# A change to a kernel

A Trainium2 kernel in raw Bass. Each change is traced through the code before it is run; then its result is given, and at the end why.

## The inputs

From the reference program:

~~~python
kernel_name = 'mk_gnn_resnorm_d1_gnn_r8_827ac8'
_drawn_inputs = setup_inputs
def setup_inputs(seed: int=0):
    np.random.seed(seed)
    _w = jnp.asarray
    def _rec_inputs():
        import jax
        import jax.numpy as jnp
        _gk = jax.random.key(seed)
        x = -0.000202 + 1 * jax.random.normal(jax.random.fold_in(_gk, 1), (12500, 64), jnp.float32)
        src = jax.random.randint(jax.random.fold_in(_gk, 2), (200000,), 0, 12500, jnp.int32)
        dst = jnp.minimum((12500 * jax.random.uniform(jax.random.fold_in(_gk, 3), (200000,)) ** 2.0).astype(jnp.int32), 99999)
        _o = jnp.argsort(dst, stable=True)
        src = src[_o]
        dst = dst[_o]
        edge_attr_41 = -0.000138925 + 0.999911 * jax.random.normal(jax.random.fold_in(_gk, 12), (200000, 41), jnp.float32)
        return (x, src, dst, edge_attr_41)
    x, src, dst, edge_attr_41 = _rec_inputs()
    def _L0_gnn_setup():
        import jax, jax.numpy as jnp
        import numpy as np
        N_NODES = 12500
        N_EDGES = 150000
        NODE_F = 64
        EDGE_F = 41
        EPS = 1e-05
        def _bn(x, gamma, beta):
            m = x.mean(axis=0)
            v = x.var(axis=0)
            return gamma * (x - m) * jax.lax.rsqrt(v + EPS) + beta
        key = jax.random.key(seed)
        ks = jax.random.split(key, 12)
        cat = 2 * NODE_F + EDGE_F
        return {'node_feats': jax.random.normal(ks[0], (N_NODES, NODE_F), dtype=jnp.float32), 'edge_feats': jax.random.normal(ks[1], (N_EDGES, EDGE_F), dtype=jnp.float32), 'src': jax.random.randint(ks[2], (N_EDGES,), 0, N_NODES, dtype=jnp.int32), 'dst': jax.random.randint(ks[3], (N_EDGES,), 0, N_NODES, dtype=jnp.int32), 'W1': jax.random.normal(ks[4], (NODE_F, cat), dtype=jnp.float32) / np.sqrt(cat), 'b1': jnp.zeros((NODE_F,), dtype=jnp.float32), 'W2': jax.random.normal(ks[5], (NODE_F, cat), dtype=jnp.float32) / np.sqrt(cat), 'b2': jnp.zeros((NODE_F,), dtype=jnp.float32), 'g1': jnp.ones((NODE_F,), dtype=jnp.float32), 'bt1': jnp.zeros((NODE_F,), dtype=jnp.float32), 'g2': jnp.ones((NODE_F,), dtype=jnp.float32), 'bt2': jnp.zeros((NODE_F,), dtype=jnp.float32), 'g3': jnp.ones((NODE_F,), dtype=jnp.float32), 'bt3': jnp.zeros((NODE_F,), dtype=jnp.float32)}
    _L0_gnn_all = _L0_gnn_setup()
    _L0_gnn_in = {k: v for k, v in _L0_gnn_all.items() if k in ('W1', 'b1', 'W2', 'b2', 'g1', 'bt1', 'g2', 'bt2', 'g3', 'bt3')}
    del _L0_gnn_all
    return {'x': x, 'src': src, 'dst': dst, 'edge_attr_41': edge_attr_41, 'L0_gnn_W1': _L0_gnn_in['W1'], 'L0_gnn_b1': _L0_gnn_in['b1'], 'L0_gnn_W2': _L0_gnn_in['W2'], 'L0_gnn_b2': _L0_gnn_in['b2'], 'L0_gnn_g1': _L0_gnn_in['g1'], 'L0_gnn_bt1': _L0_gnn_in['bt1'], 'L0_gnn_g2': _L0_gnn_in['g2'], 'L0_gnn_bt2': _L0_gnn_in['bt2'], 'L0_gnn_g3': _L0_gnn_in['g3'], 'L0_gnn_bt3': _L0_gnn_in['bt3']}
def setup_inputs(seed=0):
    import zlib
    import numpy as np
    out = dict(_drawn_inputs(seed))
    spreads = {'L0_gnn_b1': (0.0, 2.0),
     'L0_gnn_b2': (0.0, 0.1),
     'L0_gnn_g1': (1.0, 0.6),
     'L0_gnn_bt1': (0.0, 0.8),
     'L0_gnn_g2': (1.0, 0.6),
     'L0_gnn_bt2': (0.0, 2.0),
     'L0_gnn_g3': (1.0, 0.2),
     'L0_gnn_bt3': (0.0, 0.1)}
    factors = {}
    for name, (base, spread) in spreads.items():
        noise = np.random.default_rng([zlib.crc32(name.encode()), seed]).standard_normal(out[name].shape)
        drawn = base * np.exp(spread * noise) if base else spread * noise
        out[name] = jnp.asarray(drawn.astype(out[name].dtype))
    for name, factor in factors.items():
        out[name] = (out[name] * factor).astype(out[name].dtype)
    return out
~~~

## The kernel

This version passes the check below. Parts that the changes do not touch are left out, as marked.

~~~python
import numpy as np
import concourse.bass as bass
from concourse import mybir
from contextlib import ExitStack
F32 = mybir.dt.float32
I32 = mybir.dt.int32
ALU = mybir.AluOpType
ACT = mybir.ActivationFunctionType
AX = mybir.AxisListType
N_NODES, N_EDGES, F, EDGE_F = 12500, 200000, 64, 41
EPS = 1e-5
P = 128
HALF = 512
TILES = HALF // P
GROUPS = N_EDGES // (2 * HALF)
CHUNK = 3
CHUNKS = GROUPS // CHUNK
T_HALF = (N_EDGES - GROUPS * 2 * HALF) // 2
T_P = 80
T_TILES = T_HALF // T_P
HALVES = 2 * GROUPS + 2
# ... lines 22 to 24 left out
N_PAD = NODE_TILES * P
WIN = 84
# ... lines 27 to 38 left out
        self.half, self.tile, self.tiles = half, tile, half // tile
FULL, RAGGED = Halves(HALF, P), Halves(T_HALF, T_P)
def after(eng, sem, count):
    if isinstance(count, int) and count <= 0:
        return
    eng.wait_ge(sem, count)
def rounds(eng, total, slots, body):
    for s in range(slots):
        body(s, s, 0)
    turns = total // slots
    with eng.Fori(1, turns) as i:
        for s in range(slots):
            body(i * slots + s, s, i)
    for s in range(total - turns * slots):
        body(turns * slots + s, s, turns)
class Item:
    def __init__(self, c, slot, turn):
        self.c, self.slot, self.turn = c, slot, turn
        ragged = isinstance(c, int) and c == CHUNKS
        self.size, self.groups = (RAGGED, 1) if ragged else (FULL, CHUNK)
    def cols(self, buf):
        return buf[:] if self.size is FULL else buf[:, 0, 0:self.size.half]
def pipeline(eng, slots, lag, body):
    def step(t, s, turn):
        def back(k):
            c = t - k
            if isinstance(c, int) and not 0 <= c <= CHUNKS:
                return None
            return Item(c, (s - k) % slots, turn + (s - k) // slots)
        body(back)
# ... lines 69 to 76 left out
def build(nc, xt, x_nodes, src_t, src_r, dst_t, dst_r, dst_h, dst_hr, e_main,
          x, w_dst, w_src, w_edges, norms, out):
    ctx = ExitStack()
    with ctx:
        def dram(name, shape, dt=F32):
# ... lines 82 to 88 left out
        edge_mem = dram("edge_mem", [GROUPS, P, HALF])
        near_mem = dram("near_mem", [GROUPS, P, TILES * WIN])
        edge_mem_r = dram("edge_mem_r", [P, T_HALF])
        def keep(name, shape, dt=F32):
            return ctx.enter_context(nc.sbuf_tensor(name, shape, dt))
        def sem(name):
            return ctx.enter_context(nc.semaphore(name))
        def chunk_of(c):
            return edge_mem[bass.ds(c * CHUNK, CHUNK)].rearrange("k p w -> p k w")
        ident = keep("ident", [P, P])
        fold = keep("fold", [P, P])
        base_s = keep("base_s", [1, HALVES], I32)
        base_c = keep("base_c", [1, CHUNKS + 1, 8], I32)
        flag = keep("flag", [1, 1], I32)
        beyond = keep("beyond", [1, 1])
        flag3 = keep("flag3", [1, 1], I32)
        rel = keep("rel", [P, GROUPS, 2 * TILES])
        rel_r = keep("rel_r", [T_P, 2 * T_TILES])
        dst_tf = keep("dst_tf", [P, GROUPS, 2 * TILES])
        dst_rf = keep("dst_rf", [T_P, 2 * T_TILES])
        iota_row = keep("iota_row", [P, WIN])
        gb = keep("gb", [P, 6])
        bn1 = keep("bn1", [P, 2])
        bn2 = keep("bn2", [P, 2])
        bn3 = keep("bn3", [P, 2])
        tmp = keep("tmp", [P, 12])
        bumps = sem("bumps")
        agg = keep("agg", [P, N_PAD])
        C_SLOTS = 12
# ... lines 118 to 124 stand in the diff
            def sb(name, shape, dt=F32):
                return stage.enter_context(nc.sbuf_tensor(name, shape, dt))
            S = 4
            src_idx = sb("src_idx", [P, GROUPS, 2 * TILES], I32)
            src_idx_r = sb("src_idx_r", [T_P, 2 * T_TILES], I32)
            idx_pair = [sb(f"idx{s}", [P, 2, 2 * TILES], I32) for s in range(2)]
            idx = [idx_pair[s // 2][:, s % 2] for s in range(S)]
            rows = [sb(f"rows{s}", [P, TILES, 2, F]) for s in range(S)]
# ... lines 133 to 135 left out
            with_w = [sb(f"with_w{s}", [P, 2, F]) for s in range(S)]
            hot = [into_pair[s // 2][0:WIN, s % 2] for s in range(S)]
            e_in = [into_pair[s][WIN:WIN + E_ROWS] for s in range(2)]
            q_in = [with_w[s][0:Q_ROWS] for s in range(S)]
            d_in = sb("d_in", [WIN, 2, 2, HALF])
            near_pair = [sb(f"near_one{s}", [P, 2, TILES, WIN]) for s in range(2)]
# ... lines 142 to 148 left out
            stats = sb("stats", [P, GROUPS + 1, 6])
# ... lines 150 to 158 left out
            more = s_all[:, 4:7].rearrange("p s k w -> p (s k w)")
# ... lines 160 to 173 left out
            xg_ps = [stage.enter_context(nc.psum_tensor(f"xg_ps{s}", [P, HALF], F32)) for s in range(3)]
            node_ps = stage.enter_context(nc.psum_tensor("node_ps", [P, HALF], F32))
# ... lines 176 to 181 left out
            iota_ps = node_ps[:, HALVES:HALVES + WIN]
            tiles_in, tiles_cast, places_made, iota_set, near_made = (
                sem(n) for n in ("tiles_in", "tiles_cast", "places_made", "iota_set", "near_made"))
# ... lines 185 to 196 left out
            ahead = [sem(f"ahead{s}") for s in range(S)]
# ... lines 198 to 215 left out
            def _(sp):
# ... lines 217 to 229 left out
                for row, main, ragged in ((base_f, low[:, 0, :], low_r[:, 0, :]), (base_i, low_i[:], low_ri[:]),
                                          (reach, low[:, 2, :], low_r[:, 2, :])):
                    sp.dma_start(row[:, 0:2 * GROUPS].rearrange("a (p h) -> (a p) h", p=D_ROWS), main).then_inc(bases_out, 16)
                    sp.dma_start(row[:, 2 * GROUPS:].rearrange("a (p h) -> (a p) h", p=2), ragged).then_inc(bases_out, 16)
                sp.wait_ge(bases_out, 8 * 16)
                sp.dma_start(base_s[:], base_i).then_inc(bases_in, 16)
# ... lines 236 to 242 stand in the diff
                    sp.dma_start(early[n] if n < EARLY else s_in[n - EARLY], chunk_of(c)).then_inc(z_ahead, 16)
                def store_near(j, s):
                    sp.wait_ge(near_made, j + 1)
                    sp.dma_start(near_mem[bass.ds(j * 2, 2)].rearrange("k p w -> p k w"),
                                 near_pair[s][:].rearrange("p k t n -> p k (t n)")).then_inc(near_stored[s], 16)
                def spread_dst(j):
                    after(sp, hot_ready, j * 2)
                    if isinstance(j, int) and j == PAIRS_OF - 1:
                        sp.dma_start(d_in[:, 0], dst_f[:, j * 4 * HALF:MAIN].rearrange("a (h w) -> a h w", h=2).partition_broadcast(WIN)
                                     ).then_inc(d_loaded, 16)
                        sp.dma_start(d_in[:, 1, :, 0:T_HALF], dst_f[:, MAIN:].rearrange("a (h w) -> a h w", h=2).partition_broadcast(WIN)
                                     ).then_inc(d_loaded, 16)
                    else:
                        sp.dma_start(d_in[:].rearrange("p q h w -> p (q h w)"), dst_f[:, bass.ds(j * 4 * HALF, 4 * HALF)].partition_broadcast(WIN)
                                     ).then_inc(d_loaded, 16)
                def four_bases(i):
                    _, bases = nc.values_load_multi_w_load_instructions(
                        base_s[:, bass.ds(i * 2 * S, 2 * S)], engines=[mybir.EngineType.SP], min_val=0, max_val=N_PAD - WIN,
                        skip_runtime_bounds_check_because="the bases are clipped to this range where they are made")
                    return bases
                def load(j, s, bases, general):
# ... lines 264 to 272 left out
                    sp.dma_start(e_in[s], e_main[bass.ds(j, 1)].rearrange("a r q h w -> (a r) q h w")).then_inc(loaded[s], 16)
                    if not general:
                        for q in range(2):
                            sp.dma_start(q_in[2 * s + q][:, 0, :], q_table[bass.ds(bases[4 * s + 2 * q], Q_ROWS), :]).then_inc(q_low[2 * s + q], 16)
                    if general:
                        for q in range(2):
                            with sp.Fori(0, WINDOWS) as w:
                                sp.wait_ge(win_used, (j * 2 + q) * WINDOWS + w + 1)
                                sp.dma_start(qw_in[:], q_table[bass.ds(w * WIN, WIN), :]).then_inc(win_loaded, 16)
                def all_groups(general):
# ... lines 283 to 290 left out
                    else:
                        for j in range(PAIRS_OF):
                            if j % 2 == 0:
                                bases = four_bases(j // 2)
# ... lines 295 to 301 left out
                    sp.wait_ge(z_ahead, 16 * (EARLY + C_SLOTS))
# ... lines 303 to 311 left out
            def _(gp):
                def gather(j, g, s, size, table):
                    first = isinstance(g, int) and g < 2 * S
                    if s % 2 == 0 and not first:
                        gp.wait_ge(idx_ready, j - 3 + (isinstance(j, int) and j == PAIRS_OF - 1))
# ... lines 317 to 347 left out
            def _(pe):
                pe.wait_ge(w_in, 16)
                pe.wait_ge(w_in2, (4 + S) * 16)
                for n in range(BLOCKS):
                    pe.wait_ge(x_loaded[n], 16)
                    for i, part in enumerate(PARTS_OF_BLOCK):
                        after(pe, v_copied if i % 2 else p_copied, (n - 1) * 2 + i // 2 + 1)
                        for b in range(part.start, part.stop):
                            mm = pe.matmul(both_ps[i][:, b - part.start], x_in[n][:, b, :], w_both[:], start=True, stop=True)
# ... lines 357 to 361 left out
                def window(to, s, w, which, height, first, last):
                    for h in range(2):
                        mm = pe.matmul(to[h * F:(h + 1) * F, 0:w], which(h)[0:height], into_z[s][0:height, h, 0:w], start=first, stop=last)
                    return mm
                def group(g, s, turn, size, general):
# ... lines 367 to 398 left out
                    if isinstance(g, int) and g < S:
                        after(pe, xg_ready, g - 1)
                        for t in range(size.tiles):
                            mm = pe.transpose(xg_ps[s][:, t * size.tile:(t + 1) * size.tile], edges(t), eye)
                        mm.then_inc(turned, 1)
                        pe.wait_ge(xg_ready, g + 1)
                        mm = pe.matmul(to[:, 0:w], w_rows, xg[s % 2][:, 0:w], start=False, stop=True)
                    else:
                        after(pe, z_copied, g - S + 1)
                        for t in range(size.tiles):
                            mm = pe.transpose(xg_ps[s][:, t * size.tile:(t + 1) * size.tile], edges(t), eye)
# ... lines 410 to 450 left out
                def copy_rows(g, s, size):
                    act.wait_ge(turned, g + 1)
                    after(act, z_ready, g - 1)
                    act.activation(xg[s % 2][:, 0:size.half], xg_ps[s][:, 0:size.half], ACT.Copy).then_inc(xg_ready, 1)
# ... lines 455 to 506 left out
            def _(v):
# ... lines 508 to 560 left out
                def near_of(j, s, turn):
                    if isinstance(j, int) and j == PAIRS_OF - 1:
                        to, places, shape = near_pair[s][:, 0], rel[:, GROUPS - 1:GROUPS, 0:TILES], [P, TILES, WIN]
                        places = places.rearrange("p k (t a) -> p (k t) a", a=1)
                        row = iota_ps.rearrange("p (a n) -> p a n", a=1)
                    else:
                        to, places, shape = near_pair[s][:], rel[:, bass.ds(j * 2, 2), 0:TILES], [P, 2, TILES, WIN]
                        places = places.rearrange("p k (t a) -> p k t a", a=1)
                        row = iota_ps.rearrange("p (a b n) -> p a b n", a=1, b=1)
                    after(v, near_stored[s], 16 * turn)
                    v.tensor_tensor(to, row.broadcast_to(shape), places.broadcast_to(shape), ALU.is_equal).then_inc(near_made, 1)
                def make_hot(g, s, turn, size, general):
                    if s % 2 == 0:
                        v.wait_ge(d_loaded, 32 * turn + 16 * (s // 2) + (32 if isinstance(g, int) and g == GROUPS - 1 else 16))
                    if not general:
                        shape = [WIN, 2, size.half]
# ... lines 577 to 579 left out
                    else:
                        v.sem_inc(bumps, 1)
                        with v.Fori(0, WINDOWS) as k:
                            v.wait_ge(win_used, g * WINDOWS + k + 1)
                            for h in range(2):
                                hots = v.tensor_scalar(hot[s][:, h, 0:size.half], d_in[:, s % 2, h, 0:size.half],
                                                       win_col[0:WIN, bass.ds(k, 1)], None, ALU.is_equal)
                            hots.then_inc(win_hot, 1)
                        v.wait_ge(win_hot, g * WINDOWS + WINDOWS)
                        v.sem_inc(hot_ready, 1)
                def group(g, s, turn, size, general):
# ... lines 591 to 602 left out
                    else:
                        v.wait_ge(z_ready, g + 1)
                        v.tensor_tensor(z, z, xg_ps[s][:, part], ALU.add).then_inc(z_copied, 1)
                    v.wait_ge(z_copied, g + 1)
                    v.bn_stats(stats[:, bass.ds(g, 1), :].rearrange("p a k -> p (a k)"), z_sb[s][:, 0:size.half]).then_inc(z_counted, 1)
# ... lines 608 to 611 left out
                def all_groups(general):
# ... lines 613 to 621 left out
                    v.bn_aggr(tmp[:, 10:12], stats[:, 0:COUNTED, :]).then_inc(summed_up, 1)
                    v.wait_ge(summed_up, 1)
                    v.tensor_scalar(summary[:, 0:1], tmp[:, 10:11], 0.0, float(COUNTED * HALF), ALU.mult, ALU.add).then_inc(summed_up, 1)
# ... lines 625 to 640 left out
        stage = ExitStack()
        with stage:
            def sb(name, shape, dt=F32):
                return stage.enter_context(nc.sbuf_tensor(name, shape, dt))
            s_buf_r = sb("s_buf_r", [P, T_HALF])
            more_pair = [sb(f"more{n}", [P, 2 * CHUNK, HALF]) for n in range(MORE // 2)]
            more = [more_pair[n // 2][:, n % 2 * CHUNK:(n % 2 + 1) * CHUNK] for n in range(MORE)]
            more_loaded = [sem(f"more_loaded{n}") for n in range(MORE // 2)]
            more_kept = sem("more_kept")
            S, FIRST = C_SLOTS, EARLY + MORE
            stats = sb("stats2", [P, GROUPS + 1, 6])
            pair_ps = stage.enter_context(nc.psum_tensor("pair_ps", [P, 512], F32))
            z_loaded = [sem(f"z_loaded{s}") for s in range(S)]
            r_loaded, gated, s_counted, s_kept = sem("r_loaded"), sem("gated"), sem("s_counted"), sem("s_kept")
            aggr, paired, rooted, bn2_steps = sem("aggr2"), sem("paired2"), sem("rooted2"), sem("bn2_steps")
            high = sb("high", [P, 2])
            high_count = sb("high_count", [1, 1])
            ones_col = sb("ones_col", [P, 1])
# ... lines 659 to 682 stand in the diff
                    sp.wait_ge(gated, EARLY + 2 * n + 2)
                    sp.dma_start(chunk_pair(n), more_pair[n][:]).then_inc(more_kept, 16)
                sp.wait_ge(s_kept, 16 * EARLY)
                sp.wait_ge(more_kept, 16 * (MORE // 2))
            @blk.scalar
            def _(act):
                for n in range(EARLY):
                    act.activation(early[n], early[n], ACT.Sigmoid, scale=bn1[:, 0:1], bias=bn1[:, 1:2]).then_inc(gated, 1)
                for n in range(MORE):
                    if n % 2 == 0:
                        act.wait_ge(more_loaded[n // 2], 16)
                    act.activation(more[n], more[n], ACT.Sigmoid, scale=bn1[:, 0:1], bias=bn1[:, 1:2]).then_inc(gated, 1)
                def gate(n, c, s, turn):
                    after(act, z_loaded[s], 16 * turn)
                    act.activation(s_in[s], s_in[s], ACT.Sigmoid, scale=bn1[:, 0:1], bias=bn1[:, 1:2]).then_inc(gated, 1)
                in_order(act, gate)
                act.wait_ge(r_loaded, 16)
                act.activation(s_buf_r[:], s_buf_r[:], ACT.Sigmoid, scale=bn1[:, 0:1], bias=bn1[:, 1:2]).then_inc(gated, 1)
                act.wait_ge(aggr, 3)
                act.activation(tmp[:, 7:8], tmp[:, 6:7], ACT.Sqrt).then_inc(rooted, 1)
                act.preload_act_table_set("natural_log_exp_and_others")
# ... lines 704 to 709 stand in the diff
            @blk.vector
            def _(v):
# ... lines 712 to 728 stand in the diff
                v.bn_stats(stats[:, GROUPS, :], s_buf_r[:]).then_inc(s_counted, 1)
                norm_coefficients(v, stats[:], s_counted, CHUNKS + 1, gb[:, 2:3], gb[:, 3:4], bn2,
                                  tmp, pair_ps, aggr, paired, rooted, bn2_steps)
                v.tensor_tensor(high[:, 0:1], bn2[:, 0:1], bn2[:, 1:2], ALU.add).then_inc(high_steps, 1)
                v.wait_ge(high_steps, 1)
                v.tensor_tensor(high[:, 0:1], high[:, 0:1], bn2[:, 1:2], ALU.max).then_inc(high_steps, 1)
                v.wait_ge(high_steps, 2)
                v.tensor_scalar(high[:, 1:2], high[:, 0:1], PLAIN_MAX, None, ALU.is_ge).then_inc(high_set, 1)
                v.wait_ge(highs, 1)
                v.tensor_tensor(high_count[:], pair_ps[0:1, 2:3], beyond[:], ALU.add).then_inc(high_steps, 1)
                v.wait_ge(high_steps, 3)
# ... lines 740 to 747 stand in the diff
                pe.wait_ge(ones_set, 3)
                pe.wait_ge(high_set, 1)
                pe.matmul(pair_ps[0:1, 2:3], high[:, 1:2], ones_col[:], start=True, stop=True).then_inc(highs, 1)
        stage = ExitStack()
# ... lines 752 to 758 stand in the diff
            near_by_half = [near[s][:].rearrange("p (k h t) n -> p k h t n", k=CHUNK, h=2) for s in range(2)]
            near_w = near[0]
            lin = near[1][:].rearrange("p j n -> p (j n)")[:, 0:CHUNK * HALF].rearrange("p (k w) -> p k w", k=CHUNK)
# ... lines 762 to 795 stand in the diff
                    pipeline(eng, S, lag, lambda back: step(back, False))
                with eng.Else():
                    pipeline(eng, S, lag, lambda back: step(back, True))
                eng.nop()
            @blk.sync
            def _(sp):
                def step(back, general):
                    m = back(0)
                    if m and not here(m):
                        after(sp, h_ready, m.c - S + 1)
                        sp.dma_start(m.cols(s_in[m.slot]), chunk_of(m.c) if m.size is FULL else edge_mem_r).then_inc(z_loaded[m.slot], 16)
                    m = back(S)
                    if m and m.size is FULL and not general:
                        after(sp, summed, (m.c - 1) * CHUNK)
                        sp.dma_start(near_by_half[m.slot % 2][:, :, 0].rearrange("p k t n -> p k (t n)"),
                                     near_mem[bass.ds(m.c * CHUNK, CHUNK)].rearrange("k p w -> p k w")).then_inc(near_loaded[m.slot % 2], 16)
                by_path(sp, S, step)
            @blk.scalar
            def _(act):
# ... lines 815 to 846 stand in the diff
                def step(back, general):
                    if m := back(1):
                        gp.wait_ge(maxed if general else logged, m.c + 1)
                        gp.tensor_tensor(m.cols(h_buf[m.slot % H]), m.cols(h_buf[m.slot % H]), m.cols(s_in[m.slot]), ALU.mult).then_inc(h_ready, 1)
                by_path(gp, 1, step)
            @blk.tensor
            def _(pe):
                def window_sums(m, k, hots):
# ... lines 855 to 882 stand in the diff
                                with pe.Fori(0, WINDOWS) as w:
                                    pe.wait_ge(win_near, g * WINDOWS + w + 1)
                                    window_sums(m, k, near_w).then_inc(win_summed, 1)
                                pe.wait_ge(win_summed, (g + 1) * WINDOWS)
                                pe.sem_inc(summed, 1)
                by_path(pe, 3, step)
            @blk.vector
            def _(v):
# ... lines 891 to 897 stand in the diff
                def dst_of(m, table, table_r, k):
# ... lines 899 to 924 stand in the diff
                        row, engines=[mybir.EngineType.DVE], min_val=0, max_val=N_PAD - WIN,
# ... lines 926 to 950 stand in the diff
                        v.wait_ge(lined, m.c + 1)
                        v.tensor_tensor(m.cols(h_buf[m.slot % H]), m.cols(h_buf[m.slot % H]), m.cols(lin), ALU.max).then_inc(maxed, 1)
                    copy_rows(back(2))
                    if m := back(3):
                        part = win_rel[0:m.size.tile, 0:2 * m.size.tiles]
                        for k in range(m.groups):
                            g = m.c * CHUNK + k
                            with v.Fori(0, WINDOWS) as w:
                                v.wait_ge(win_added, g * WINDOWS + w + 1)
                                v.tensor_scalar(part, dst_of(m, dst_tf, dst_rf, k), win_start[0:m.size.tile, bass.ds(w, 1)],
                                                None, ALU.subtract).then_inc(rel_made, 1)
# ... lines 962 to 974 stand in the diff
                    all_plain()
                with v.Else():
                    v.sem_inc(win_added, 1)
                    pipeline(v, S, 3, step_general)
                v.nop()
        chunks.close()
        stage = ExitStack()
        with stage:
            def sb(name, shape, dt=F32):
                return stage.enter_context(nc.sbuf_tensor(name, shape, dt))
# ... lines 985 to 987 left out
            PARTS = [slice(c, min(c + COLS, N_HALF)) for c in range(0, N_HALF, COLS)]
            N = len(PARTS)
# ... lines 990 to 1003 left out
            stats = sb("stats3", [P, N, 6])
            shift = sb("shift", [P, 1])
            y_ps = [stage.enter_context(nc.psum_tensor(f"y_ps{s}", [P, 512], F32)) for s in range(S)]
# ... lines 1007 to 1012 left out
            centred, squared, averaged, logged, inverted, inv_squared, multiplied, divided, refined, stored = (
# ... lines 1014 to 1027 left out
            def _(gp):
                gp.memset(eps[:], EPS).then_inc(averages, 1)
                gp.memset(average[:], 0.0).then_inc(averages, 1)
                gp.wait_ge(averages, 2)
                for h in range(2):
                    lanes = slice(h * F, (h + 1) * F)
                    gp.memset(average[lanes, lanes], 1.0 / F).then_inc(averages, 1)
                gp.wait_ge(averages, 4)
                gp.tensor_tensor(centre[:], ident[:], average[:], ALU.subtract).then_inc(centres, 1)
                gp.wait_ge(centres, 1)
                gp.tensor_tensor(centre_x[:], centre[:], centre[:], ALU.add).then_inc(centres, 1)
                def finish(n):
                    if n % 2 == 1:
                        return
                    gp.wait_ge(divided, n + 1)
                    gp.wait_ge(refined, n + 1)
                    gp.tensor_tensor(y[:, PARTS[n]], y[:, PARTS[n]], refine[n % V][:, 0:width(n)], ALU.mult).then_inc(normed[0], 1)
                for n in range(N):
                    part = inv_dev[n % S][:, 0:width(n)]
                    gp.wait_ge(inverted, n + 1)
# ... lines 1048 to 1054 left out
            def _(pe):
                for n in range(N):
                    after(pe, f_counted, n - S + 1)
                    after(pe, f_copied, n - S + 1)
                    for h in range(2):
                        mm = pe.matmul(y_ps[n % S][h * F:(h + 1) * F, 0:width(n)], fold[:, 0:F],
# ... lines 1061 to 1147 left out
    def step(ins):
        n[0] += 1
        ins.then_inc(steps, 1)
        v.wait_ge(steps, n[0])
# ... lines 1152 to 1214 left out
~~~

## The check

Each version is built for the chip and then run in the instruction-level simulator with its race detector on. The run must end, and the outputs must be finite and agree with the reference within bounds. A version can fail by a data race, a semaphore race, a deadlock, NaN or inf, wrong values, a read of memory that it has not written, or a refusal by the build. The simulator fills memory that was never written with NaN and refuses most reads of bytes that still belong to an earlier tile.

## Change 1, to the kernel above

~~~diff
--- before.py
+++ after.py
@@ -118,7 +118,12 @@
         chunks = ctx.enter_context(ExitStack())
         s_all = chunks.enter_context(nc.sbuf_tensor("s_all", [P, C_SLOTS, CHUNK, HALF], F32))
         s_in = [s_all[:, s] for s in range(C_SLOTS)]
-        EARLY, MORE = 8, 8
+        READY_RUNS, GATE_RUNS = (range(18, 24), range(36, 42), range(54, 58)), (
+            range(12, 18), range(24, 30), range(30, 36), range(42, 48), range(48, 54), range(58, 64), range(64, CHUNKS + 1))
+        READY = [c for run in READY_RUNS for c in run]
+        GATED = [c for run in GATE_RUNS for c in run]
+        EARLY = 8
+        MORE = len(READY) - EARLY
         early = [agg[:, n * CHUNK * HALF:(n + 1) * CHUNK * HALF].rearrange("p (k w) -> p k w", k=CHUNK) for n in range(EARLY)]
         stage = ExitStack()
         with stage:
@@ -236,7 +241,7 @@
                 sp.dma_start(reach_row[:], reach).then_inc(bases_in, 16)
                 sp.dma_start(base_all[:], base_f.rearrange("a h -> (a h)").partition_broadcast(P)).then_inc(bases_in, 16)
                 def fetch_ahead(n):
-                    c = C_SLOTS + n + (MORE if n >= EARLY else 0)
+                    c = READY[n] if n < EARLY else GATED[n - EARLY]
                     last = ((c + 1) * CHUNK - 1) // 2
                     for s in range(2):
                         sp.wait_ge(z_stored[s], 16 * ((last - s) // 2 + 1))
@@ -659,24 +664,26 @@
             high_steps, high_set, highs = (sem(n) for n in ("high_steps", "high_set", "highs"))
             MAIN_CHUNKS = CHUNKS - S - FIRST
             def in_order(eng, body):
-                rounds(eng, MAIN_CHUNKS, S, lambda n, s, turn: body(n, n + S + FIRST, s, turn))
+                for n in range(MAIN_CHUNKS):
+                    body(n, GATED[n], n % S, n // S)
                 for n in range(MAIN_CHUNKS, MAIN_CHUNKS + S):
                     body(n, n % S, n % S, n // S)
             blk = stage.enter_context(nc.Block())
             @blk.sync
             def _(sp):
                 def load(n, c, s, turn):
-                    if isinstance(n, int) and n < S:
+                    if n < S:
                         return
                     after(sp, s_counted, FIRST + n - S + 1)
                     sp.dma_start(s_in[s], chunk_of(c)).then_inc(z_loaded[s], 16)
                 def chunk_pair(n):
-                    return edge_mem[(S + EARLY + 2 * n) * CHUNK:(S + EARLY + 2 * n + 2) * CHUNK].rearrange("k p w -> p k w")
+                    c = READY[EARLY + 2 * n]
+                    return edge_mem[c * CHUNK:(c + 2) * CHUNK].rearrange("k p w -> p k w")
                 for n in range(MORE // 2):
                     sp.dma_start(more_pair[n][:], chunk_pair(n)).then_inc(more_loaded[n], 16)
                 for n in range(EARLY):
                     sp.wait_ge(gated, n + 1)
-                    sp.dma_start(chunk_of(S + n), early[n]).then_inc(s_kept, 16)
+                    sp.dma_start(chunk_of(READY[n]), early[n]).then_inc(s_kept, 16)
                 in_order(sp, load)
                 sp.dma_start(s_buf_r[:], edge_mem_r).then_inc(r_loaded, 16)
                 for n in range(MORE // 2):
@@ -704,6 +711,8 @@
             @blk.gpsimd
             def _(gp):
                 gp.memset(ones_col[:], 1.0).then_inc(ones_set, 1)
+                gp.tensor_copy(base_c[:, 0:CHUNKS, 0:2 * CHUNK], base_s[:, 0:2 * GROUPS].rearrange("a (c j) -> a c j", c=CHUNKS))
+                gp.tensor_copy(base_c[:, CHUNKS, 0:2], base_s[:, 2 * GROUPS:])
                 gp.wait_ge(s_counted, EARLY)
                 gp.wait_ge(s_kept, 16 * EARLY)
                 gp.memset(agg[:], 0.0)
@@ -712,17 +721,17 @@
                 for n in range(EARLY):
                     v.wait_ge(gated, n + 1)
                     for k in range(CHUNK):
-                        ins = v.bn_stats(stats[:, (C_SLOTS + n) * CHUNK + k, :], early[n][:, k, :])
+                        ins = v.bn_stats(stats[:, READY[n] * CHUNK + k, :], early[n][:, k, :])
                     ins.then_inc(s_counted, 1)
                 for n in range(MORE):
                     v.wait_ge(gated, EARLY + n + 1)
                     for k in range(CHUNK):
-                        ins = v.bn_stats(stats[:, (S + EARLY + n) * CHUNK + k, :], more[n][:, k, :])
+                        ins = v.bn_stats(stats[:, READY[EARLY + n] * CHUNK + k, :], more[n][:, k, :])
                     ins.then_inc(s_counted, 1)
                 def count(n, c, s, turn):
                     v.wait_ge(gated, FIRST + n + 1)
                     for k in range(CHUNK):
-                        ins = v.bn_stats(stats[:, bass.ds(c * CHUNK + k, 1), :].rearrange("p a k -> p (a k)"), s_in[s][:, k, :])
+                        ins = v.bn_stats(stats[:, c * CHUNK + k, :], s_in[s][:, k, :])
                     ins.then_inc(s_counted, 1)
                 in_order(v, count)
                 v.wait_ge(gated, CHUNKS + 1)
@@ -740,8 +749,6 @@
                 v.tensor_scalar(high_count[:], high_count[:], 0.5, None, ALU.is_ge).then_inc(high_steps, 1)
                 v.wait_ge(high_steps, 4)
                 v.tensor_copy(flag3[:], high_count[:])
-                v.tensor_copy(base_c[:, 0:CHUNKS, 0:2 * CHUNK], base_s[:, 0:2 * GROUPS].rearrange("a (c j) -> a c j", c=CHUNKS))
-                v.tensor_copy(base_c[:, CHUNKS, 0:2], base_s[:, 2 * GROUPS:])
             @blk.tensor
             def _(pe):
                 pair_sums(pe, fold, tmp, pair_ps, aggr, paired)
@@ -752,7 +759,7 @@
         with stage:
             def sb(name, shape, dt=F32):
                 return stage.enter_context(nc.sbuf_tensor(name, shape, dt))
-            H, BATCH, KEPT = 6, 6, C_SLOTS + EARLY + MORE
+            H = 6
             h_buf = [sb(f"h_buf{s}", [P, CHUNK, HALF]) for s in range(H)]
             h_rows = [sb(f"h_rows{s}", [P, CHUNK, TILES, P]) for s in range(2)]
             near = [sb(f"near{s}", [P, CHUNK * 2 * TILES, WIN]) for s in range(2)]
@@ -762,34 +769,26 @@
             near_loaded = [sem(f"near_loaded{s}") for s in range(2)]
             win_start = sb("win_start", [P, WINDOWS])
             win_rel = sb("win_rel", [P, 2 * TILES])
-            turn_ps = [stage.enter_context(nc.psum_tensor(f"turn_ps{s}", [P, TILES, P], F32)) for s in range(4)]
-            sum_ps = [stage.enter_context(nc.psum_tensor(f"sum_ps{s}", [P, 512], F32)) for s in range(CHUNK)]
-            iota_ps = stage.enter_context(nc.psum_tensor("iota_ps", [P, 512], F32))
+            turn_ps = [stage.enter_context(nc.psum_tensor(f"turn_ps{s}", [P, CHUNK, TILES, P], F32)) for s in range(2)]
+            sum_ps = stage.enter_context(nc.psum_tensor("sum_ps", [P, 512], F32))
+            iota_bank = stage.enter_context(nc.psum_tensor("iota_ps", [P, 512], F32))
+            iota_ps = iota_bank[:, 0:WIN]
             iota_set = sem("iota_set3")
             loads_so_far = [(MAIN_CHUNKS + S - 1 - s) // S for s in range(S)]
             gated = sem("gated3")
             cleared, raised, capped, logged, lined, maxed, h_ready = (
                 sem(n) for n in ("cleared", "raised", "capped", "logged", "lined", "maxed", "h_ready"))
-            rows_by_act = sem("rows_by_act")
             h_turned, rows_ready, near_ready, summed, rel_made, win_near, win_summed, win_added = (
                 sem(n) for n in ("h_turned", "rows_ready", "near_ready", "summed", "rel_made", "win_near", "win_summed", "win_added"))
-            def turn_of(m, k):
-                return turn_ps[(m.slot * CHUNK + k) % 4]
-            def helped(c):
-                return isinstance(c, int) and c < KEPT
-            def wait_rows(eng, c, k):
-                if helped(c):
-                    if k == 1:
-                        after(eng, rows_by_act, c + 1)
-                    else:
-                        after(eng, rows_ready, 2 * c + 1 + k // 2)
-                else:
-                    eng.wait_ge(rows_ready, c * CHUNK - KEPT + k + 1)
+            def sum_of(k, h):
+                return sum_ps[h * F:(h + 1) * F, k * WIN:(k + 1) * WIN]
             def here(m):
                 return isinstance(m.c, int) and m.c < S
             def ready(m):
-                return isinstance(m.c, int) and m.c < KEPT
+                return m.c < S or m.c in READY
             blk = stage.enter_context(nc.Block())
+            def item(c):
+                return Item(c, c % S, c // S)
             def by_path(eng, lag, step):
                 rare = eng.value_load(flag3[:], min_val=0, max_val=1)
                 with eng.If(rare < 1):
@@ -815,32 +814,38 @@
                 def gate(m):
                     act.wait_ge(z_loaded[m.slot], 16 * m.turn + 16 * loads_so_far[m.slot])
                     act.activation(m.cols(s_in[m.slot]), m.cols(s_in[m.slot]), ACT.Sigmoid, scale=bn1[:, 0:1], bias=bn1[:, 1:2]).then_inc(gated, 1)
-                def step(back, general):
-                    if m := back(1):
-                        act.wait_ge(capped if general else raised, m.c + 1)
-                        act.activation(m.cols(h_buf[m.slot % H]), m.cols(h_buf[m.slot % H]), ACT.Ln, bias=1.0).then_inc(logged, 1)
-                    if (m := back(0)) and m.slot % BATCH == KEPT % BATCH and not ready(m):
-                        act.preload_act_table_set("sigmoid_and_others")
-                        for k in range(BATCH):
-                            if ahead := back(-k):
-                                gate(ahead)
-                        act.preload_act_table_set("natural_log_exp_and_others")
-                    if (m := back(3)) and helped(m.c):
-                        act.wait_ge(h_turned, m.c * CHUNK + 2)
-                        after(act, summed, (m.c - 2) * CHUNK + 2)
-                        act.activation(h_rows[m.slot % 2][:, 1], turn_of(m, 1)[:], ACT.Copy).then_inc(rows_by_act, 1)
-                    if m := back(0):
-                        if not ready(m):
-                            act.wait_ge(gated, m.c - KEPT + 1)
-                        elif not here(m):
-                            act.wait_ge(z_loaded[m.slot], 16 * m.turn + 16 * loads_so_far[m.slot])
-                        after(act, h_turned, (m.c - H + 1) * CHUNK)
-                        act.activation(m.cols(h_buf[m.slot % H]), m.cols(s_in[m.slot]), ACT.Exp, scale=bn2[:, 0:1], bias=bn2[:, 1:2]).then_inc(raised, 1)
-                        if general:
-                            after(act, maxed, m.c)
-                            act.activation(m.cols(lin), m.cols(s_in[m.slot]), ACT.Identity,
-                                           scale=bn2[:, 0:1], bias=bn2[:, 1:2]).then_inc(lined, 1)
-                by_path(act, 1, step)
+                def raise_chunk(m, general):
+                    if not ready(m):
+                        act.wait_ge(gated, GATED.index(m.c) + 1)
+                    elif not here(m):
+                        act.wait_ge(z_loaded[m.slot], 16 * m.turn + 16 * loads_so_far[m.slot])
+                    after(act, h_turned, (m.c - H + 1) * CHUNK)
+                    act.activation(m.cols(h_buf[m.slot % H]), m.cols(s_in[m.slot]), ACT.Exp, scale=bn2[:, 0:1], bias=bn2[:, 1:2]).then_inc(raised, 1)
+                    if general:
+                        after(act, maxed, m.c)
+                        act.activation(m.cols(lin), m.cols(s_in[m.slot]), ACT.Identity,
+                                       scale=bn2[:, 0:1], bias=bn2[:, 1:2]).then_inc(lined, 1)
+                def log_chunk(m, general):
+                    act.wait_ge(capped if general else raised, m.c + 1)
+                    act.activation(m.cols(h_buf[m.slot % H]), m.cols(h_buf[m.slot % H]), ACT.Ln, bias=1.0).then_inc(logged, 1)
+                def all_chunks(general):
+                    for c in range(CHUNKS + 1):
+                        if c > 0:
+                            log_chunk(item(c - 1), general)
+                        for run in GATE_RUNS:
+                            if c == run[0]:
+                                act.preload_act_table_set("sigmoid_and_others")
+                                for one in run:
+                                    gate(item(one))
+                                act.preload_act_table_set("natural_log_exp_and_others")
+                        raise_chunk(item(c), general)
+                    log_chunk(item(CHUNKS), general)
+                rare = act.value_load(flag3[:], min_val=0, max_val=1)
+                with act.If(rare < 1):
+                    all_chunks(False)
+                with act.Else():
+                    all_chunks(True)
+                act.nop()
             @blk.gpsimd
             def _(gp):
                 gp.iota(win_start[:], [[WIN, WINDOWS]], base=0, channel_multiplier=0, allow_small_or_imprecise_dtypes=True).then_inc(cleared, 1)
@@ -855,28 +860,28 @@
                     n = m.size
                     for t in range(n.tiles):
                         for h in range(2):
-                            mm = pe.matmul(sum_ps[k][h * F:(h + 1) * F, 0:WIN], h_rows[m.slot % 2][0:n.tile, k, t, h * F:(h + 1) * F],
+                            mm = pe.matmul(sum_of(k, h), h_rows[m.slot % 2][0:n.tile, k, t, h * F:(h + 1) * F],
                                            hots[0:n.tile, h * n.tiles + t, :], start=(t == 0), stop=(t == n.tiles - 1))
                     return mm
                 def step(back, general):
                     if m := back(2):
                         pe.wait_ge(h_ready, m.c + 1)
+                        after(pe, rows_ready, m.c - 1)
                         for k in range(m.groups):
-                            if not isinstance(m.c, int) or m.c * CHUNK + k >= 4:
-                                wait_rows(pe, m.c - 2 if k == 0 else m.c - 1, (k + 2) % CHUNK)
                             for t in range(m.size.tiles):
-                                mm = pe.transpose(turn_of(m, k)[0:m.size.tile, t, :], h_buf[m.slot % H][:, k, t * m.size.tile:(t + 1) * m.size.tile], ident[:])
+                                mm = pe.transpose(turn_ps[m.slot % 2][0:m.size.tile, k, t, :], h_buf[m.slot % H][:, k, t * m.size.tile:(t + 1) * m.size.tile], ident[:])
                             mm.then_inc(h_turned, 1)
                     if m := back(3):
                         if not general:
                             pe.wait_ge(near_ready, m.c + 1)
                             if m.size is FULL:
                                 pe.wait_ge(near_loaded[m.slot % 2], 16 * (m.turn * (S // 2) + m.slot // 2 + 1))
+                        pe.wait_ge(rows_ready, m.c + 1)
                         for k in range(m.groups):
                             g = m.c * CHUNK + k
-                            wait_rows(pe, m.c, k)
                             if not general:
-                                after(pe, win_added, g - CHUNK + 1)
+                                if k == 0:
+                                    after(pe, win_added, m.c * CHUNK)
                                 window_sums(m, k, near[m.slot % 2][:, 2 * TILES * k:2 * TILES * (k + 1)]).then_inc(summed, 1)
                             else:
                                 pe.sem_inc(bumps, 1)
@@ -891,7 +896,7 @@
                 def equal(hots, places):
                     shape = list(hots.shape)
                     n = len(shape) - 2
-                    row, at = iota_ps[0:shape[0], 0:WIN], places
+                    row, at = iota_ps[0:shape[0], :], places
                     row = row.rearrange("p (a n) -> p a n", a=1) if n == 1 else row.rearrange("p (a b n) -> p a b n", a=1, b=1)
                     at = at.rearrange("p (j a) -> p j a", a=1) if n == 1 else at.rearrange("p k (j a) -> p k j a", a=1)
                     return v.tensor_tensor(hots, row.broadcast_to(shape), at.broadcast_to(shape), ALU.is_equal)
@@ -899,26 +904,24 @@
                     if m.size is RAGGED:
                         return table_r[:]
                     return table[:, bass.ds(m.c * CHUNK + k, 1), :].rearrange("p g j -> p (g j)")
-                def add(m, k, h, base):
+                def add(k, h, base):
                     lanes = agg[h * F:(h + 1) * F, bass.ds(base, WIN)]
-                    return v.tensor_tensor(lanes, lanes, sum_ps[k][h * F:(h + 1) * F, 0:WIN], ALU.add)
-                def copy_group(m, k):
-                    if m and k < m.groups and not (helped(m.c) and k == 1):
-                        g = m.c * CHUNK + k
-                        v.wait_ge(h_turned, g + 1)
-                        after(v, summed, g - 2 * CHUNK + 1)
-                        at = (slice(0, m.size.tile), slice(0, m.size.tiles))
-                        v.tensor_copy(h_rows[m.slot % 2][:, k][at], turn_of(m, k)[at]).then_inc(rows_ready, 1)
+                    return v.tensor_tensor(lanes, lanes, sum_of(k, h), ALU.add)
                 def copy_rows(m):
-                    for k in range(CHUNK):
-                        copy_group(m, k)
-                def add_group(m, k, bases):
-                    if m and k < m.groups:
-                        g = m.c * CHUNK + k
-                        v.wait_ge(summed, g + 1)
-                        after(v, win_added, g)
-                        add(m, k, 0, bases[2 * k])
-                        add(m, k, 1, bases[2 * k + 1]).then_inc(win_added, 1)
+                    if m:
+                        v.wait_ge(h_turned, m.c * CHUNK + m.groups)
+                        after(v, summed, (m.c - 1) * CHUNK)
+                        if m.size is FULL:
+                            v.tensor_copy(h_rows[m.slot % 2][:], turn_ps[m.slot % 2][:]).then_inc(rows_ready, 1)
+                        else:
+                            v.tensor_copy(h_rows[m.slot % 2][0:T_P, 0, 0:T_TILES], turn_ps[m.slot % 2][0:T_P, 0, 0:T_TILES]).then_inc(rows_ready, 1)
+                def add_chunk(m, bases):
+                    if m:
+                        v.wait_ge(summed, m.c * CHUNK + m.groups)
+                        for k in range(m.groups):
+                            after(v, win_added, m.c * CHUNK + k)
+                            add(k, 0, bases[2 * k])
+                            add(k, 1, bases[2 * k + 1]).then_inc(win_added, 1)
                 def bases_of(m):
                     row = base_c[:, m.c, 0:2 * m.groups]
                     _, bases = nc.values_load_multi_w_load_instructions(
@@ -926,25 +929,20 @@
                         skip_runtime_bounds_check_because="the bases are clipped to this range where they are made")
                     return bases
                 def all_plain():
-                    def item(c):
-                        return Item(c, c % S, c // S) if 0 <= c <= CHUNKS else None
+                    def chunk(c):
+                        return item(c) if 0 <= c <= CHUNKS else None
                     bases = None
-                    for t in range(CHUNKS + 4):
-                        rows, sums, hots = item(t - 2), item(t - 3), item(t - 1)
-                        copy_group(rows, 0)
-                        copy_group(rows, 1)
-                        add_group(sums, 0, bases)
-                        copy_group(rows, 2)
-                        add_group(sums, 1, bases)
-                        if m := hots:
+                    for t in range(CHUNKS + 3):
+                        sums, soon, rows = chunk(t - 2), chunk(t - 1), chunk(t)
+                        add_chunk(sums, bases)
+                        bases = bases_of(soon) if soon else None
+                        if m := rows:
                             after(v, summed, (m.c - 1) * CHUNK)
                             if m.size is RAGGED:
                                 equal(near[m.slot % 2][0:T_P, 0:2 * T_TILES, :], rel_r[:]).then_inc(near_ready, 1)
                             else:
                                 equal(near_by_half[m.slot % 2][:, :, 1], rel[:, m.c * CHUNK:(m.c + 1) * CHUNK, TILES:]).then_inc(near_ready, 1)
-                        coming = bases_of(rows) if rows else None
-                        add_group(sums, 2, bases)
-                        bases = coming
+                        copy_rows(rows)
                 def step_general(back):
                     if m := back(1):
                         v.wait_ge(logged, m.c + 1)
@@ -962,13 +960,13 @@
                                 v.wait_ge(rel_made, g * WINDOWS + w + 1)
                                 equal(near_w[0:m.size.tile, 0:2 * m.size.tiles, :], part).then_inc(win_near, 1)
                                 v.wait_ge(win_summed, g * WINDOWS + w + 1)
-                                add(m, k, 0, w * WIN)
-                                add(m, k, 1, w * WIN).then_inc(win_added, 1)
+                                add(k, 0, w * WIN)
+                                add(k, 1, w * WIN).then_inc(win_added, 1)
                     if m := back(0):
                         v.wait_ge(raised, m.c + 1)
                         v.tensor_scalar(m.cols(h_buf[m.slot % H]), m.cols(h_buf[m.slot % H]), EXP_CAP, None, ALU.min).then_inc(capped, 1)
                 v.wait_ge(cleared, 1)
-                v.tensor_copy(iota_ps[:, 0:WIN], iota_row[:]).then_inc(iota_set, 1)
+                v.tensor_copy(iota_ps, iota_row[:]).then_inc(iota_set, 1)
                 v.wait_ge(iota_set, 1)
                 rare = v.value_load(flag3[:], min_val=0, max_val=1)
                 with v.If(rare < 1):
~~~

### Trace

1. The hunks, in order.
- Chunk lists: `READY`, `GATED`; `MORE = len(READY) - EARLY`.
- `fetch_ahead`: chunk from `READY`/`GATED`; `early`, `s_in`, `z_stored`.
- Stage 2 `in_order`, `load`, `chunk_pair`, `s_kept` stores: static indices into `edge_mem`.
- The two `base_c` copies move from VectorE to GpSimd.
- `stats` rows follow `READY`/`GATED`.
- Stage 3 PSUM: `turn_ps` 2 × [P,3,4,128], one `sum_ps`, `iota_bank`; `rows_by_act`, `turn_of`, `helped`, `wait_rows` go; `sum_of`, `item` come.
- ScalarE: static `all_chunks`; `gated`, `z_loaded`, `h_turned`.
- PE: new waits on `rows_ready`, `win_added`.
- VectorE: `copy_rows`, `add_chunk`, new lags in `all_plain`, `add` signature.

2. Constants. GROUPS = 200000 // 1024 = 195, CHUNKS = 65, T_HALF = 160, T_TILES = 2. `READY` has 6+6+4 = 16, so MORE = 8 as before. `GATED` has 6×6 + 2 = 38 entries, the last being the ragged 65. MAIN_CHUNKS = 65 − 12 − 16 = 37, so `GATED[0..36]` ends at 64. Chunks 0–11, the 16 and the 37 cover 0–64 once, and every `stats` row is written.

3. `fetch_ahead`. n = 0..7 gives chunks 18–23, 36, 37; n = 8..19 gives `GATED[0..11]` = 12–17, 24–29 into `s_in[0..11]`, which is what `in_order` treats as n = 0..11. The `z_stored` waits follow c: c = 37 gives last = 113 // 2 = 56, waits 16×29 and 16×28. The lines calling `fetch_ahead` (264 to 272) are left out.

4. `chunk_pair`. `READY[8..15]` = 38–41, 54–57; pairs start at 38, 40, 54, 56 and are contiguous, matching `more[n]` and its `stats` rows. The last twelve trips n = 37..48 load chunk n % 12 into slot n % 12, unchanged.

5. `base_c` on GpSimd. Both operands are SBUF int32 on one partition, legal there. `base_s` is loaded in stage 1; the reader `bases_of` sits in the next block. The GpSimd `memset(agg)` was ordered to stage 3 by the same block boundary.

6. PSUM. A `turn_ps` is 3×4×128×4 = 6144 bytes, 3 banks; two take 6, with `sum_ps` and `iota_bank` 8 of 8. Each k fills one 2048-byte bank. `sum_of` reaches column 3×84 = 252. Do three groups in one bank clear each other? The Trainium skill, "PSUM — Partial Sum Buffer", warns that a first matmul clears the bits of the bank on its quadrants, but leaves the data. Group k ends before k+1 starts, and h = 0, 1 use partitions 0–63 and 64–127. The sums stand. PE writes for chunk c follow `after(pe, win_added, m.c * CHUNK)`, and VectorE reads after `summed >= 3c + groups`, so the two never share the bank.

7. Reuse of `turn_ps` and `h_rows`. PE transposes chunk c after `rows_ready >= c − 1`, the copy of chunk c−2 from the same buffer. The copy of chunk c waits `summed >= 3(c − 1)`, the sums of chunk c−2. Ragged chunk: `h_turned >= 196`, reached at 195 + 1. Both reuses are ordered.

8. ScalarE. `gated3` counts in `GATED` order, so `GATED.index(c) + 1` names the right gate. At c = 12 the run gates 12–17; chunk 17 is loaded after `h_ready >= 6`, while ScalarE has already logged chunk 11. At c = 64, chunk 65 needs `h_ready >= 54`. `raise_chunk(c)` waits `h_turned >= 3(c − 5)`, the transposes of chunk c−6.

9. Does the new lag in `all_plain` close a cycle? Assume the plain path. VectorE at t: `add_chunk(t−2)`, `equal(t)`, `copy_rows(t)`. PE at step u: transpose u−2, then sums u−3, so its order is T0, T1, S0, T2, S1, T3, …
- t = 0: `equal(0)`, copy(0) waits `h_turned >= 3` (T0).
- t = 1: `equal(1)`, copy(1) waits 6 (T1, no `rows_ready` wait at 0).
- S0 needs `near_ready >= 1`, `rows_ready >= 1`, `near_loaded`.
- t = 2: add(0) waits `summed >= 3` (S0); `equal(2)` waits `summed >= 3`; copy(2) waits T2, which needs `rows_ready >= 1`.
- S1 waits `win_added >= 3`, given by add(0) at t = 2.
- t = 3: add(1) needs S1, then copy(3) needs T3, which comes after S1 and needs `rows_ready >= 2`.
- End: t = 65 copies 65; t = 67 adds 65 after S65, which needs `win_added >= 195` from add(64) at t = 66.
PE and VectorE alone form no cycle.

10. The sync queue. At step t it loads z for chunk t after `h_ready >= t − 11`, then near for chunk t−12 after `summed >= 3(t − 13)`, the sums of chunk t−14. So the z load of chunk c stands behind S(c−15). The gate at c = 12 needs z(17), behind near(4), which waits on S2. S2 needs T2, T3 ahead of it on PE with `h_ready >= 4`, copy(2) and add(1), none of which needs chunk 12. ScalarE earlier reached raise(11), which needs T5, behind S3, which needs near(3) at step 15. That stands behind z(15), after `h_ready >= 4`, and `summed >= 6`; both come from chunks already logged. In general, up to c = 64, S(c) needs `h_ready >= c + 2`, T(c+1) coming before it on PE, and S(c−1). The queue moves on.

11. `near` reuse. `equal(c)` writes half 1 of `near[c % 2]` after S(c−2), the last reader. The ragged `equal` writes rows 0:4 of `near[1]` after `summed >= 192` (S63); the last DMA into `near[1]` was chunk 63, which S63 waited for.

12. `add_chunk`. Windows of successive groups overlap in `agg`; `after(v, win_added, 3c + k)` puts each pair behind the last. The two halves use disjoint partitions. `bases` for chunk t−1 are loaded at t and used at t+1, when `sums` is chunk t−1; t = 66 loads row 65 with 2 values. `iota_ps` is read only by VectorE after `iota_set`.

13. General path. `ready` is now called only with static chunks. `copy_rows(back(2))` receives a loop value; `after` then emits a plain wait, and inside the loop c − 1 is not negative by the unchanged `pipeline`. PE's window matmul follows `win_near`, which follows `win_added`. Lines 69 to 76 are left out.

14. Weighing. No fault follows from the printed lines. The riskiest new access is PE's write into the single `sum_ps` bank while VectorE may still be adding; `after(pe, win_added, m.c * CHUNK)` closes it. The remaining doubt lies in the left-out callers of `fetch_ahead`. The version is forecast to pass.

Verdict before the run: it passes the check (chance of passing: 80 in 100).

### Result

The version passed the check. It also gave the right result on a Trainium2 chip.

## Why change 1 passed

A near version failed with a data race:

~~~text
PsumBankConflict: PSUM bank conflict (core 0): PE WRITE(sum_ps0) and the earlier DVE READ(sum_ps0) both use PSUM bank 6, partitions 0-31, and nothing orders them: the earlier instruction is DVE instruction #1044 and engine PE is only synchronized with DVE instructions through #1043.
Prior Instruction I-20782 : DVE TensorTensor out=[dt.float32@near1_set+336:[[2016, 128], [672, 3], [1, 336]]] in=[dt.float32@sum_ps0_set+252:[[512, 128], [0, 3], [0, 4], [1, 84]], dt.float32@rel_set+28:[[1560, 128], [8, 3], [1, 4], [0, 84]]] op=AluOpType.is_equal  update:S[near_ready]++1
[cut]
~~~

From that version to this one (the hunks that bear on the fault; 5 others are left out):

~~~diff
--- before.py
+++ after.py
@@ -771,6 +771,7 @@
             win_rel = sb("win_rel", [P, 2 * TILES])
             turn_ps = [stage.enter_context(nc.psum_tensor(f"turn_ps{s}", [P, CHUNK, TILES, P], F32)) for s in range(2)]
-            sum_ps = [stage.enter_context(nc.psum_tensor(f"sum_ps{s}", [P, 512], F32)) for s in range(2)]
-            iota_ps = sum_ps[0][:, CHUNK * WIN:(CHUNK + 1) * WIN]
+            sum_ps = stage.enter_context(nc.psum_tensor("sum_ps", [P, 512], F32))
+            iota_bank = stage.enter_context(nc.psum_tensor("iota_ps", [P, 512], F32))
+            iota_ps = iota_bank[:, 0:WIN]
             iota_set = sem("iota_set3")
             loads_so_far = [(MAIN_CHUNKS + S - 1 - s) // S for s in range(S)]
@@ -780,6 +781,6 @@
             h_turned, rows_ready, near_ready, summed, rel_made, win_near, win_summed, win_added = (
                 sem(n) for n in ("h_turned", "rows_ready", "near_ready", "summed", "rel_made", "win_near", "win_summed", "win_added"))
-            def sum_of(m, k, h):
-                return sum_ps[m.slot % 2][h * F:(h + 1) * F, k * WIN:(k + 1) * WIN]
+            def sum_of(k, h):
+                return sum_ps[h * F:(h + 1) * F, k * WIN:(k + 1) * WIN]
             def here(m):
                 return isinstance(m.c, int) and m.c < S
@@ -880,5 +881,6 @@
                             g = m.c * CHUNK + k
                             if not general:
-                                after(pe, win_added, g - 2 * CHUNK + 1)
+                                if k == 0:
+                                    after(pe, win_added, m.c * CHUNK)
                                 window_sums(m, k, near[m.slot % 2][:, 2 * TILES * k:2 * TILES * (k + 1)]).then_inc(summed, 1)
                             else:
@@ -914,11 +916,11 @@
                         else:
                             v.tensor_copy(h_rows[m.slot % 2][0:T_P, 0, 0:T_TILES], turn_ps[m.slot % 2][0:T_P, 0, 0:T_TILES]).then_inc(rows_ready, 1)
-                def add_group(m, k, bases):
-                    if m and k < m.groups:
-                        g = m.c * CHUNK + k
-                        v.wait_ge(summed, g + 1)
-                        after(v, win_added, g)
-                        add(m, k, 0, bases[2 * k])
-                        add(m, k, 1, bases[2 * k + 1]).then_inc(win_added, 1)
+                def add_chunk(m, bases):
+                    if m:
+                        v.wait_ge(summed, m.c * CHUNK + m.groups)
+                        for k in range(m.groups):
+                            after(v, win_added, m.c * CHUNK + k)
+                            add(k, 0, bases[2 * k])
+                            add(k, 1, bases[2 * k + 1]).then_inc(win_added, 1)
                 def bases_of(m):
                     row = base_c[:, m.c, 0:2 * m.groups]
~~~

The tightest place is the PSUM budget of the third stage. The two `turn_ps` tiles take 6144 bytes each, 6 banks together, which leaves 2 of 8.

The near version spent both on two `sum_ps` tiles and put the iota row in spare columns: `iota_ps = sum_ps[0][:, CHUNK * WIN:(CHUNK + 1) * WIN]`. The message names that read: I-20782, the `is_equal` at `sum_ps0_set+252` (3 × 84), against a PE write to `sum_ps0` in bank 6, likely a `window_sums` matmul into columns below 252. The columns are disjoint, but nothing ordered the pair.

The rule is in the message and in the Trainium skill, "PSUM — Partial Sum Buffer": two engines on one bank and quadrant at once collide, even on different columns.

This version gives the row its own bank, `iota_ps = iota_bank[:, 0:WIN]`, which only VectorE touches in the printed lines. On the plain path the single `sum_ps` is then taken in turns. PE writes chunk c after `after(pe, win_added, m.c * CHUNK)`, the last add of chunk c−1. VectorE reads after `v.wait_ge(summed, m.c * CHUNK + m.groups)`, the last matmul of chunk c. Dropping either wait: not run.

The trace in hindsight. Steps 6 and 12 decided it: 8 of 8 banks, the two waits that alternate PE and VectorE on `sum_ps`, and `iota_ps` left to VectorE. Step 12 did not say that the separate bank is what protects the iota reads; the near version's message shows it. Steps 3 and 13 rested on left-out lines: the callers of `fetch_ahead` and the body of `pipeline`. Step 5 assumed that the block boundary orders the `base_c` copies before `bases_of`. Step 9 assumed the plain path. The pass settles the `fetch_ahead` and `base_c` doubts for the path taken; the near version's message shows the plain path, since its `is_equal` reads `rel` and raises `near_ready` as in `all_plain`, and this version printed no message.

To carry over. When a change repacks PSUM tiles into fewer banks, list for each bank every engine that touches it, constants such as an iota row included. Check that a semaphore orders each pair on the same bank and quadrant, because disjoint columns do not separate them.
